# A change to a kernel

A Trainium2 kernel in raw Bass. Each change is traced through the code before it is run; then its result is given, and at the end why.

## The inputs

From the reference program:

~~~python
kernel_name = 'mk_seq_preln_d1_jaxref_r8_37d413'
~~~

The reference program's inputs, by name, type and shape:

~~~text
L0_attn_x: float32 [16, 256, 128]
L0_attn_W_in: float32 [128, 256]
L0_attn_b_in: float32 [256]
L0_attn_W_gate: float32 [128, 256]
L0_attn_b_gate: float32 [256]
L0_attn_conv_w: float32 [256, 1, 4]
L0_attn_conv_b: float32 [256]
L0_attn_A_log: float32 [256, 16]
L0_attn_D_skip: float32 [256]
L0_attn_W_delta: float32 [256, 256]
L0_attn_b_delta: float32 [256]
L0_attn_W_B: float32 [256, 16]
L0_attn_W_C: float32 [256, 16]
L0_attn_W_out: float32 [256, 128]
L0_attn_b_out: float32 [128]
L0_ffn_Wqkv: float32 [6, 128, 3072]
L0_ffn_q_scale: float32 [6, 64]
L0_ffn_k_scale: float32 [6, 64]
L0_ffn_Wo: float32 [6, 1024, 128]
L0_ffn_ln_g: float32 [6, 128]
L0_ffn_ln_b: float32 [6, 128]
L0_ffn_W1: float32 [6, 128, 682]
L0_ffn_b1: float32 [6, 682]
L0_ffn_W2: float32 [6, 341, 128]
L0_ffn_b2: float32 [6, 128]
~~~

## The kernel

This version passes the check below. Parts that the changes do not touch are left out, as marked.

~~~python
import concourse.bass as bass
from concourse import mybir
from contextlib import ExitStack
BATCH, SEQ, DIM = 16, 256, 128
TOKENS = BATCH * SEQ
P = 128
GROUP = 512
GROUPS = TOKENS // GROUP
SEQ_PER_GROUP = GROUP // SEQ
CHUNKS = SEQ // P
D_INNER, D_STATE, CONV = 256, 16, 4
MT = D_INNER // P
DEPTH, HEADS, HEAD, WINDOW = 6, 16, 64, 32
INNER = HEADS * HEAD
HALF = HEAD // 2
PAIRS = HEADS // 2
HID = int(DIM * 4 * 2 / 3)
HT = [(m * P, min(P, HID - m * P)) for m in range((HID + P - 1) // P)]
NHT = len(HT)
NLN = 4
SPAN = 2 * WINDOW
STEPS = 2
STEP_PAIRS = PAIRS // STEPS
STEP_HEADS = 2 * STEP_PAIRS
UNITS = 4
STEP_COLS = INNER // STEPS
V_BUF = 4
TS_BUF = 4
LAYER = BATCH * UNITS
PER_GROUP = SEQ_PER_GROUP * UNITS
LAG_TURN, LAG_V, LAG_SHIFT = 2, 3, 4
LAG_SCORES, LAG_SUM, LAG_PTURN, LAG_VALUES, LAG_OUT, LAG_ADD = 6, 7, 8, 9, 10, 11
LAG_STAGE, LAG_MEAN, LAG_VAR, LAG_NORMED = 17, 19, 21, 22
LAG_UP, LAG_DOWN = (23, 25, 27), 29
TURN = 32
FINAL = {67: 0, 68: 1, 69: 2, 70: 3, 71: 4, 74: 5, 80: 6, 86: 7}
def layer_slots(e, body):
    for k in range(TURN):
        body(0, k)
    with e.Fori(0, DEPTH - 1) as l:
        for k in range(TURN, TURN + LAYER):
            body(l, k)
    for k in range(TURN, max(FINAL) + 1):
        body(DEPTH - 1, k)
def final_at(l, k):
    return FINAL.get(k) if isinstance(l, int) and l == DEPTH - 1 else None
def unit_at(l, k, lag):
    t = k - lag
    if t < 0 or isinstance(l, int) and t >= LAYER:
        return None
    return l * LAYER + t, l * BATCH + t // UNITS, t // UNITS % 2, t % UNITS // 2, t % 2
def step_at(l, k, lag):
    t = k - lag
    if t < 0 or t % 2 or isinstance(l, int) and t >= LAYER:
        return None
    return l * (BATCH * STEPS) + t // 2, l * BATCH + t // UNITS, t // UNITS % 2, t // 2 % STEPS, t // 2
def v_at(l, k):
    t = k - LAG_V
    if t < 0 or isinstance(l, int) and t >= LAYER:
        return None
    return l * LAYER + t, t // UNITS % 2, t % 2, l * (BATCH * STEPS) + t // 2, t // 2, t // 2 % STEPS
def group_at(l, k, lag):
    t = k - lag
    if t < 0 or t % PER_GROUP or isinstance(l, int) and t >= LAYER:
        return None
    return t // PER_GROUP % GROUPS, l * GROUPS + t // PER_GROUP
LN_SCALE = float(2 ** 32)
NORM_FLOOR = 1e-24
LN_EPS = 1e-5
MASKED = -3.0e38
EXP_LN_SET = "natural_log_exp_and_others"
def build(nc, t, out):
    f32, bf16 = mybir.dt.float32, mybir.dt.bfloat16
    ALU, ACT, AX = mybir.AluOpType, mybir.ActivationFunctionType, mybir.AxisListType
    ctx = ExitStack()
    with ctx:
        def sb(name, shape, dt=f32):
            return ctx.enter_context(nc.sbuf_tensor(name, shape, dt))
        credit = {}
        def sem(name, credits=0):
            s = ctx.enter_context(nc.semaphore(name))
            credit[name] = credits
            return (s, credits)
        def item(e, s, n):
            e.wait_ge(s[0], n + (1 + s[1]))
        def slot(e, s, n):
            e.wait_ge(s[0], n + 1)
        def give_credits(e, sems):
            for s in sems:
                e.sem_inc(s[0], s[1])
# ... lines 91 to 104 left out
        NPAR = 3 + 2 * NHT
# ... lines 106 to 122 left out
        ARENA = 30976
        arena = sb("arena", [P, ARENA])
        at = [0]
        def cut(cols):
            a = arena[:, at[0]:at[0] + cols]
            at[0] += cols
            assert at[0] <= ARENA, at[0]
            return a
        kT = [cut(PAIRS * (WINDOW + SEQ)).rearrange("p (a t) -> p a t", a=PAIRS) for _ in range(2)]
        vs = [cut(CHUNKS * STEP_COLS).rearrange("p (c n) -> p c n", c=CHUNKS) for _ in range(V_BUF)]
# ... lines 133 to 143 left out
        def gl(n, m):
            return (hid_last[1][:, :], xnT[:, (n + GROUPS // 2) % GROUPS * GROUP:(n + GROUPS // 2) % GROUPS * GROUP + GROUP], hid_last[0][:, :])[m]
        at[0] = attention_at
        for buffers in (xc, sq2, rstd):
# ... lines 148 to 153 left out
        NDA, NH_BUF, NHC = 2, 4, 4
# ... lines 155 to 157 left out
        w_delta = cut(MT * D_INNER).rearrange("p (k n) -> p k n", k=MT)
        w_bc = cut(MT * P).rearrange("p (k n) -> p k n", k=MT)
        w_out = cut(MT * DIM).rearrange("p (k n) -> p k n", k=MT)
        conv_w = cut(MT * CONV).rearrange("p (m k) -> p m k", m=MT)
        mpar = cut(8 * MT).rearrange("p (m k) -> p m k", m=MT)
        a_neg = cut(MT * D_STATE).rearrange("p (m n) -> p m n", m=MT)
        sel = cut(2 * D_STATE * P // 2).bitcast(bf16).rearrange("p (n m) -> p n m", n=2 * D_STATE)
        assert at[0] <= ffn_at
        at[0] = ffn_at
        cacc, zabs, zexp, zpos, delta, dx, gated = ([cut(GROUP) for _ in range(MT)] for _ in range(7))
        zlog = zexp
        dbx = [cut(GROUP) for _ in range(NH_BUF)]
        hst = [cut(GROUP) for _ in range(NHC)]
        c_sb = [x.rearrange("p s t -> p (s t)")[:, 0:GROUP] for x in xz]
        hc = cacc + [cut(GROUP) for _ in range(NHC - MT)]
        r1 = cut(GROUP)
        r2 = cut(GROUP)
        bc_parts = cut(GROUP // 2).bitcast(bf16)
        pxc, psq, prstd = (cut(GROUP) for _ in range(3))
        sgate = [xT, xnT]
        QK = ctx.enter_context(nc.psum_tensor("qk", [P, INNER], f32))
        VOB = ctx.enter_context(nc.psum_tensor("vob", [P, 512], f32))
        TRB = ctx.enter_context(nc.psum_tensor("trb", [P, 512], f32))
        SC = ctx.enter_context(nc.psum_tensor("sc", [P, 2 * 512], f32))
        OB = ctx.enter_context(nc.psum_tensor("ob", [P, 2 * 512], f32))
        bank = [QK[:, 0:512], QK[:, 512:1024], VOB[:, :], TRB[:, :], SC[:, 0:512], SC[:, 512:1024], OB[:, 0:512], OB[:, 512:1024]]
        dA = [bank[2][:, :], bank[3][:, :]]
        const_in = sem("const_in")
        lpar_in = sem("lpar_in")
        cleared = sem("cleared")
        ident_in = sem("ident_in")
        x_in = [sem(f"x_in{g}") for g in range(GROUPS)]
        x_turned = sem("x_turned")
        x_kept = sem("x_kept")
        ln_in = sem("ln_in")
        ln_mean = sem("ln_mean")
        ln_xc = sem("ln_xc", NLN)
        ln_sq = sem("ln_sq")
        ln_var = sem("ln_var")
        ln_log = sem("ln_log", NLN)
        ln_rstd = sem("ln_rstd")
        ln_aff = sem("ln_aff")
        ln_out = sem("ln_out", NLN)
        in_done = sem("in_done")
        in_used = [sem(f"in_used{n}", 1) for n in range(2 * MT)]
        conv_step = sem("conv_step")
        conv_done = sem("conv_done", MT)
        act_done = sem("act_done", MT)
        sg_done = sem("sg_done")
        a_done = sem("a_done")
        d_done = sem("d_done")
        z_abs = sem("z_abs")
        z_exp = sem("z_exp")
        z_log = sem("z_log")
        z_pos = sem("z_pos")
        delta_done = sem("delta_done")
        dx_done = sem("dx_done")
        bc_done = sem("bc_done")
        bc_step = sem("bc_step")
        bc_split = sem("bc_split", 1)
        b_ready = sem("b_ready")
        c_ready = sem("c_ready")
        dA_done = sem("dA_done")
        dA_clear = sem("dA_clear")
        dbx_done = sem("dbx_done", MT)
        scan_done = sem("scan_done", NDA)
        c_kept = sem("c_kept", 1)
        hc0_done = sem("hc0_done", 2)
        hc1_done = sem("hc1_done", 2)
        y_step = sem("y_step", NHC)
        y_skip = sem("y_skip", MT)
        g_done = sem("g_done")
        mo_done = sem("mo_done", 1)
        mo_used = sem("mo_used", 1)
        p_mean = sem("p_mean")
        p_xc = sem("p_xc")
        p_sq = sem("p_sq")
        p_var = sem("p_var")
        p_log = sem("p_log", 1)
        p_rstd = sem("p_rstd")
        p_out = sem("p_out", 1)
        wqkv_in = [sem(f"wqkv_in{n}") for n in range(3)]
        wo_in = sem("wo_in")
        w1_in = sem("w1_in")
# ... lines 242 to 251 left out
        roped = sem("roped", 2)
        summed = sem("summed", 2)
        scaled = sem("scaled", 4)
        tr_done = sem("tr_done", 2 * TS_BUF)
        tr_evac = sem("tr_evac", 1)
        vproj_done = sem("vproj_done", 2 * UNITS)
        v_ready = sem("v_ready", 1)
        vs_in = sem("vs_in")
        s_open = sem("s_open")
# ... lines 261 to 267 left out
        pt_done = sem("pt_done", 4)
        pt_evac = sem("pt_evac")
        pv_open = sem("pv_open")
        pv_done = sem("pv_done", V_BUF)
        o_evac = sem("o_evac", 2)
        wo_done = sem("wo_done", 1)
        x_added = sem("x_added")
        up_done = sem("up_done")
        gelu_done = sem("gelu_done")
        hid_done = sem("hid_done")
        y_done = sem("y_done", 1)
        x_next = sem("x_next", GROUPS)
        f_sum = sem("f_sum")
        f_turned = sem("f_turned", 2)
        f_ready = sem("f_ready", 2)
        f_out = [sem(f"f_out{u}") for u in range(2)]
        block = ctx.enter_context(nc.Block())
        OUT_AT, D_AT, Z_AT, BC_AT, NORM_AT = 2, 5, 9, 13, 14
        def scan_loop(e, body):
            body(0, True, False)
            with e.Fori(1, GROUPS - 1) as g:
                body(g, False, False)
            body(GROUPS - 1, False, True)
        def group_loop(e, first, last, body):
            with e.Fori(first, last) as i:
                body(i)
        def swapped(a):
            return a.rearrange("p h (s e) -> p h s e", s=2)[:, :, ::-1, :]
        B_IN, B_GATE, CONV_B, B_DELTA, D_SK, B_OUT = range(6)
        @block.sync
        def _(sp):
            small = [
                (ident16[:], t["ident16"]), (mask[:], t["mask"]),
                (base_q[:], t["rope_q"]), (base_k[:], t["rope_k"]), (sel, t["sel"]),
                (w_in, t["L0_attn_W_in"]), (w_gate, t["L0_attn_W_gate"]),
                (w_delta, t["L0_attn_W_delta"].rearrange("(k p) n -> p k n", p=P)),
                (w_out, t["L0_attn_W_out"].rearrange("(k p) n -> p k n", p=P)),
# ... lines 305 to 310 left out
            for copy in range(4):
                w = w_bc[:, :, 32 * copy:32 * copy + 32]
                small.append((w[:, :, 0:D_STATE], t["L0_attn_W_B"].rearrange("(k p) n -> p k n", p=P)))
                small.append((w[:, :, D_STATE:2 * D_STATE], t["L0_attn_W_C"].rearrange("(k p) n -> p k n", p=P)))
            x_rows = t["L0_attn_x"].rearrange("s n f -> (s n) f")
            sp.dma_start(ident[:], t["ident"]).then_inc(ident_in[0], 16)
# ... lines 317 to 332 left out
            def load_qkv(l, n):
                cols = slice(n * INNER, n * INNER + INNER)
                sp.dma_start(wqkv[:, cols], t["L0_ffn_Wqkv"][ds(l, 1), :, cols].rearrange("o p n -> p (o n)")).then_inc(wqkv_in[n][0], 16)
            def load_wo(l):
                sp.dma_start(wo[:], t["L0_ffn_Wo"][ds(l, 1), :, :].rearrange("o (a p) n -> p (o a) n", p=P)).then_inc(wo_in[0], 16)
            def load_w1(l):
                sp.dma_start(w1[:], t["L0_ffn_W1"][ds(l, 1), :, :].rearrange("o p n -> p (o n)")).then_inc(w1_in[0], 16)
            def load_w2(l):
                sp.dma_start(w2[:, 0:NHT - 1, :], t["L0_ffn_W2"][ds(l, 1), 0:(NHT - 1) * P, :].rearrange("o (a p) n -> p (o a) n", p=P)) \
                    .then_inc(w2_in[0], 16)
                h0, hn = HT[-1]
                sp.dma_start(w2[0:hn, NHT - 1:NHT, :], t["L0_ffn_W2"][ds(l, 1), h0:HID, :].rearrange("o p n -> p o n")).then_inc(w2_in[0], 16)
# ... lines 345 to 350 left out
            def transfer_slot(l, k):
# ... lines 352 to 371 left out
                if at_:
                    s, r = at_[0], at_[4] % V_BUF
                    if k > LAG_SHIFT:
                        sp.wait_ge(vs_in[0], s * 32)
                    item(sp, v_ready, s * 2 + 1)
                    sp.dma_start(vs[r][WINDOW:P], vn[r][0:P - WINDOW]).then_inc(vs_in[0], 16)
                    sp.dma_start(vs[r][0:WINDOW, 1, :], vn[r][P - WINDOW:P, 0, :]).then_inc(vs_in[0], 16)
                g = final_at(l, k)
                if g is not None:
                    item(sp, f_ready, g)
                    sp.dma_start(out_rows[g * GROUP:(g + 1) * GROUP, :].rearrange("(c p) f -> p c f", p=P), xtok[g % 2]).then_inc(f_out[g % 2][0], 16)
            layer_slots(sp, transfer_slot)
            for u in range(2):
                sp.wait_ge(f_out[u][0], 16 * (GROUPS // 2))
        N_CONST = 16 * (12 + 5 + 8)
        LAST_UNIT = DEPTH * LAYER - 1
        N_LPAR = 16 * (3 + 2 * NHT + 2)
        @block.gpsimd
        def _(pool):
            give_credits(pool, [summed, scaled, hc0_done, hc1_done])
            nc.gpsimd.memset(meanw[:], 1.0 / P)
            nc.gpsimd.memset(lpar_all[:], 0.0)
            nc.gpsimd.memset(eps[:], LN_EPS)
            nc.gpsimd.memset(w2[:, NHT - 1, :], 0.0)
            for u in range(2):
                nc.gpsimd.memset(hid_last[u][:], 0.0)
                nc.gpsimd.memset(xs[u][:, 0:1], 0.0)
            nc.gpsimd.memset(xs2[:, :, 0:1], 0.0)
            for m in range(MT):
                last = nc.gpsimd.memset(xz[m][:, :, 0:CONV - 1], 0.0)
            last.then_inc(cleared[0], 1)
            def scan_group(g):
                for n in range(D_STATE):
                    item(pool, c_kept, g * D_STATE + n)
                    for m in range(MT):
                        k = n * MT + m
                        item(pool, scan_done, g * (D_STATE * MT) + k)
                        slot(pool, y_step, g * (D_STATE * MT) + k)
                        nc.gpsimd.tensor_tensor(hc[k % NHC], hst[k % NHC], c_sb[n % 2], ALU.mult) \
                            .then_inc((hc0_done, hc1_done)[m][0], 1)
            group_loop(pool, 0, GROUPS, scan_group)
            item(pool, mo_used, GROUPS - 1)
            for u in range(2):
                nc.gpsimd.memset(kT[u][:, :, 0:WINDOW], 0.0)
            for n in range(V_BUF):
                last = nc.gpsimd.memset(vs[n][0:WINDOW, 0, :], 0.0)
            last.then_inc(cleared[0], 1)
            def add_halves(U, B, u, c, j):
                slot(pool, tr_done, U * 2 + 1)
                for h in range(2):
                    heads = slice(8 * h, 8 * h + 8)
                    item(pool, roped, U * 2 + h)
                    nc.gpsimd.tensor_tensor(ts[c * 2 + j][:, heads], tu[:, 0, heads], tu[:, 1, heads], ALU.add).then_inc(summed[0], 1)
            def scale(U, B, u, c, j):
                item(pool, summed, U * 2 + 1)
                pool.wait_ge(r_done[0], U + 1)
                for h in range(2):
                    part = ts[c * 2 + j][:, 8 * h:8 * h + 8, :]
                    nc.gpsimd.tensor_tensor(part, part, rnorm[j][:, 8 * h:8 * h + 8].unsqueeze(2).to_broadcast([P, 8, HEAD]), ALU.mult) \
                        .then_inc(scaled[0], 1)
            def normalise(s, B, u, j, n):
                pool.wait_ge(rinv_ready[0], s + 1)
                for h in range(2):
                    part = prob[n % 2][:, STEP_HEADS * h:STEP_HEADS * h + STEP_HEADS, :]
                    nc.gpsimd.tensor_tensor(part, part, rinv[n % 2][:, STEP_HEADS * h:STEP_HEADS * h + STEP_HEADS].unsqueeze(2)
                                            .to_broadcast([P, STEP_HEADS, SPAN]), ALU.mult).then_inc(normed[0], 1)
            def layer_slot(l, k):
                at_ = step_at(l, k, LAG_SUM)
                if at_:
                    normalise(*at_)
                at_ = unit_at(l, k, 0)
                if at_:
                    add_halves(*at_)
                    scale(*at_)
            layer_slots(pool, layer_slot)
        @block.scalar
        def _(act_e):
            A = nc.scalar.activation
            give_credits(act_e, [c_kept, ln_log, p_log, act_done, f_ready, v_ready, tr_evac, o_evac] + in_used)
            act_e.wait_ge(cleared[0], 1)
            act_e.preload_act_table_set(EXP_LN_SET)
            def norms_of(g0):
                for u in range(NLN):
                    item(act_e, ln_xc, g0 + u)
                    A(sq2[u], xc[u], ACT.Square).then_inc(ln_sq[0], 1)
                for u in range(NLN):
                    item(act_e, ln_var, g0 + u)
                    slot(act_e, ln_out, g0 + u)
                    A(rstd[u], bank[NLN + u][:], ACT.Ln, bias=eps[:, 0:1]).then_inc(ln_log[0], 1)
                    item(act_e, ln_log, g0 + u)
                    A(rstd[u], rstd[u], ACT.Exp, scale=-0.5).then_inc(ln_rstd[0], 1)
            group_loop(act_e, 0, GROUPS // NLN, lambda i: norms_of(i * NLN))
            def mamba_in(g):
                for m in range(MT):
                    item(act_e, in_done, g * (2 * MT) + m)
                    slot(act_e, conv_done, g * MT + m)
                    A(xz[m][:, :, CONV - 1:], bank[m].rearrange("p (s t) -> p s t", t=SEQ), ACT.Identity,
                      bias=mpar[:, m, B_IN:B_IN + 1]).then_inc(in_used[m][0], 1)
                for m in range(MT):
                    item(act_e, in_done, g * (2 * MT) + (MT + m))
                    A(sgate[m][:, ds(g * GROUP, GROUP)], bank[MT + m][:], ACT.Silu, bias=mpar[:, m, B_GATE:B_GATE + 1]) \
                        .then_inc(in_used[MT + m][0], 1)
                for m in range(MT):
                    item(act_e, conv_done, g * MT + m)
                    A(act[m][:, ds(g * GROUP, GROUP)], cacc[m], ACT.Silu).then_inc(act_done[0], 1)
            act_e.wait_ge(const_in[0], N_CONST)
            A(a_neg, a_neg, ACT.Exp).then_inc(a_done[0], 1)
# ... lines 479 to 481 left out
            def prepare(g, piece):
                step, m = divmod(piece, MT)
                if step == 0:
                    item(act_e, d_done, g * MT + m)
                    A(zabs[m], bank[6 + m][:], ACT.Abs, bias=mpar[:, m, B_DELTA:B_DELTA + 1]).then_inc(z_abs[0], 1)
                elif step == 1:
                    item(act_e, z_abs, g * MT + m)
                    A(zexp[m], zabs[m], ACT.Exp, scale=-1.0).then_inc(z_exp[0], 1)
                elif step == 2:
                    A(zpos[m], bank[6 + m][:], ACT.Relu, bias=mpar[:, m, B_DELTA:B_DELTA + 1]).then_inc(z_pos[0], 1)
                else:
                    item(act_e, z_exp, g * MT + m)
                    A(zlog[m], zexp[m], ACT.Ln, bias=1.0).then_inc(z_log[0], 1)
            def square_of(j):
                item(act_e, p_xc, j)
                A(psq, pxc, ACT.Square).then_inc(p_sq[0], 1)
            def root_of(j):
                item(act_e, p_var, j)
                slot(act_e, p_out, j)
                A(prstd, bank[7][:], ACT.Ln, bias=eps[:, 0:1]).then_inc(p_log[0], 1)
                item(act_e, p_log, j)
                A(prstd, prstd, ACT.Exp, scale=-0.5).then_inc(p_rstd[0], 1)
            def scan_group(g, first, last):
                for k in range(D_STATE * MT):
                    n, m = divmod(k, MT)
                    b = k % NDA
                    if 0 <= k - Z_AT * MT < 4 * MT and not last:
                        prepare(g + 1, k - Z_AT * MT)
                    if k < MT:
                        item(act_e, delta_done, g * MT + m)
                    act_e.wait_ge(scan_done[0], g * (D_STATE * MT) + (k + 1 if k >= NDA else NDA))
                    d3 = delta[m].rearrange("p (s t) -> p s t", t=SEQ)
                    a3 = dA[b].rearrange("p (s t) -> p s t", t=SEQ)
                    A(a3[:, :, 1:], d3[:, :, 1:], ACT.Exp, scale=a_neg[:, m, n:n + 1]).then_inc(dA_done[0], 1)
                    if m == 0:
                        item(act_e, c_ready, g * D_STATE + n)
                        slot(act_e, hc0_done, g * D_STATE + n)
                        slot(act_e, hc1_done, g * D_STATE + n)
                        A(c_sb[n % 2], bank[1][:], ACT.Copy).then_inc(c_kept[0], 1)
                    if k == NORM_AT * MT + MT - 1 and not first:
                        square_of(g + -1)
                if not first:
                    root_of(g + -1)
            item(act_e, a_done, 1)
            for piece in range(4 * MT):
                prepare(0, piece)
            item(act_e, dA_clear, NDA - 1)
            scan_loop(act_e, scan_group)
            square_of(GROUPS - 1)
            root_of(GROUPS - 1)
            def squares(U, B, u, c, j):
                slot(act_e, ssq_done, U)
                for h in range(2):
                    cols = slice(512 * h, 512 * h + 512)
                    act_e.wait_ge(proj_done[0], U * 2 + h + 1)
                    A(sq[j][:, cols], QK[:, cols], ACT.Square).then_inc(sq_ready[0], 1)
            def norms(U, B, u, c, j):
                act_e.wait_ge(ssqc_ready[0], U + 1)
                A(lnv[j][:], ssqc[j][:], ACT.Ln, scale=LN_SCALE).then_inc(ln_done[0], 1)
                act_e.wait_ge(ln_done[0], U + 1)
                slot(act_e, scaled, U * 2 + 1)
                A(rnorm[j][:], lnv[j][:], ACT.Exp, scale=-0.5).then_inc(r_done[0], 1)
            def turned(U, B, u, c, j, h):
                if h == 0:
                    slot(act_e, s_done, B * STEPS + 1)
                item(act_e, tr_done, U * 2 + h)
                at_col = c * P + (WINDOW if j else 0)
                A((qT, kT)[j][u][:, 4 * h:4 * h + 4, at_col:at_col + P], TRB.rearrange("p (a t) -> p a t", a=4), ACT.Copy) \
                    .then_inc(tr_evac[0], 1)
            def v_evac(V, n, c):
                item(act_e, vproj_done, V)
                if c == 0:
                    slot(act_e, pv_done, n[0])
                A(vn[n[1] % V_BUF][:, c, :], VOB[:, :], ACT.Copy).then_inc(v_ready[0], 1)
            def exps(s, B, u, j, n):
                item(act_e, sub_done, s)
                A(prob[n % 2], prob[n % 2], ACT.Exp).then_inc(exp_done[0], 1)
            def probs_evac(s, B, u, j, n):
                for h in range(2):
                    item(act_e, pt_done, s * 2 + h)
                    A(probT[:, h], OB[:, 512 * h:512 * h + 512].rearrange("p (a t) -> p a t", a=STEP_PAIRS), ACT.Copy).then_inc(pt_evac[0], 1)
            def out_evac(s, B, u, j, n):
                item(act_e, pv_done, s)
                slot(act_e, wo_done, s)
                for b in range(2):
                    dst = oT.rearrange("p a (c b t) -> p a c b t", c=CHUNKS, b=2)[:, :, :, b]
                    A(dst, OB[:, 512 * b:512 * b + 512].rearrange("p (a c t) -> p a c t", a=STEP_PAIRS, c=CHUNKS), ACT.Copy).then_inc(o_evac[0], 1)
            def stage_x(B, u, place, layer):
                slot(act_e, x_next, layer * GROUPS + place // SEQ_PER_GROUP)
                act_e.wait_ge(vproj_done[0], B * UNITS + UNITS)
                col = place * SEQ
                A(xs[u][0:64, :], xT[0:64, col:col + SEQ], ACT.Copy)
                A(xs[u][64:P, 1:SEQ], xT[64:P, col:col + SEQ - 1], ACT.Copy).then_inc(xs_ready[0], 1)
            def stage_norm(group, n):
                act_e.wait_ge(x_added[0], n * (SEQ_PER_GROUP * STEPS) + SEQ_PER_GROUP * STEPS)
                x3 = xT[:, group * GROUP:group * GROUP + GROUP].rearrange("p (s t) -> p s t", t=SEQ)
                A(xs2[0:64], x3[0:64], ACT.Copy)
                A(xs2[64:P, :, 1:SEQ], x3[64:P, :, 0:SEQ - 1], ACT.Copy).then_inc(ln_in[0], 1)
            def gelu(group, n, m, done, col):
                h0, hn = HT[m]
                act_e.wait_ge(up_done[0], n * (2 * NHT) + done + 1)
                if m == 0:
                    slot(act_e, y_done, n)
                A(gl(group, m)[0:hn], SC[0:hn, col:col + 512], ACT.Gelu, bias=lpar[0:hn, 3 + NHT + m:4 + NHT + m]).then_inc(gelu_done[0], 1)
            def layer_slot(l, k):
# ... lines 587 to 605 left out
                if at_:
                    item(act_e, ln_var, at_[1] + GROUPS)
                    item(act_e, ln_out, at_[1] + (GROUPS - 1))
                    A(rstd[0], bank[2][:], ACT.Ln, bias=eps[:, 0:1]).then_inc(ln_log[0], 1)
                    item(act_e, ln_log, at_[1] + GROUPS)
                    A(rstd[0], rstd[0], ACT.Exp, scale=-0.5).then_inc(ln_rstd[0], 1)
# ... lines 612 to 639 left out
            def with_final(l, k):
                layer_slot(l, k)
                g = final_at(l, k)
                if g is not None:
                    item(act_e, f_turned, g)
                    if g < 2:
                        item(act_e, summed, LAST_UNIT * 2 + 1)
                    else:
                        act_e.wait_ge(f_out[g % 2][0], g // 2 * 16)
                    A(xtok[g % 2], bank[g % 2].rearrange("p (c f) -> p c f", f=DIM), ACT.Copy).then_inc(f_ready[0], 1)
            act_e.wait_ge(cleared[0], 2)
            item(act_e, p_out, GROUPS - 1)
# ... lines 652 to 654 left out
        def _(dve):
            V = nc.vector
# ... lines 657 to 661 left out
            def plain_norm(g0, dst):
                def body(i):
                    for u in range(NLN):
                        item(dve, ln_mean, i * NLN + (g0 + u))
                        slot(dve, ln_out, i * NLN + (g0 + u))
                        V.tensor_tensor(xc[u], x1T[:, ds((i * NLN + u) * GROUP, GROUP)], bank[u][:], ALU.subtract).then_inc(ln_xc[0], 1)
                    for u in range(NLN):
                        item(dve, ln_rstd, i * NLN + (g0 + u))
                        V.tensor_tensor(dst[:, ds((i * NLN + u) * GROUP, GROUP)], xc[u], rstd[u], ALU.mult).then_inc(ln_out[0], 1)
                group_loop(dve, 0, GROUPS // NLN, body)
            item(dve, x_kept, GROUPS - 1)
            plain_norm(0, xnT)
            dve.wait_ge(const_in[0], N_CONST)
            item(dve, a_done, 0)
            V.tensor_scalar(a_neg, a_neg, -1.0, None, ALU.mult).then_inc(a_done[0], 1)
            def conv_group(g):
                for m in range(MT):
# ... lines 679 to 681 left out
                    V.tensor_scalar(c3, xz[m][:, :, CONV - 1:], conv_w[:, m, CONV - 1:CONV], mpar[:, m, CONV_B:CONV_B + 1],
                                    ALU.mult, ALU.add).then_inc(conv_step[0], 1)
                for tap in range(CONV - 2, -1, -1):
                    for m in range(MT):
# ... lines 686 to 688 left out
                        op = V.scalar_tensor_tensor(out=c3, in0=xz[m][:, :, tap:tap + SEQ], scalar=conv_w[:, m, tap:tap + 1],
                                                    in1=c3, op0=ALU.mult, op1=ALU.add)
                        op.then_inc(conv_step[0] if tap else conv_done[0], 1)
            group_loop(dve, 0, GROUPS, conv_group)
            steps = D_STATE * MT
            def inputs(g):
                cols = ds(g * GROUP, GROUP)
                item(dve, bc_done, g)
                V.tensor_copy(bc_parts, bank[6][:]).then_inc(bc_step[0], 1)
                for m in range(MT):
                    item(dve, z_log, g * MT + m)
                    item(dve, z_pos, g * MT + m)
                    V.tensor_tensor(delta[m], zpos[m], zlog[m], ALU.add).then_inc(delta_done[0], 1)
                item(dve, bc_step, g * 4)
                V.tensor_tensor(r1, bank[6][:], bc_parts, ALU.subtract).then_inc(bc_step[0], 1)
                item(dve, delta_done, g * MT)
                V.tensor_tensor(dx[0], delta[0], act[0][:, cols], ALU.mult).then_inc(dx_done[0], 1)
                item(dve, bc_step, g * 4 + 1)
                V.tensor_copy(bc_parts[32:64], r1[32:64])
                V.tensor_copy(bc_parts[64:P], r1[64:P]).then_inc(bc_step[0], 1)
                item(dve, bc_step, g * 4 + 2)
                V.tensor_tensor(r2[64:96], r1[64:96], bc_parts[64:96], ALU.subtract).then_inc(bc_step[0], 1)
                item(dve, bc_step, g * 4 + 3)
                V.tensor_copy(bc_parts[64:96], r2[64:96]).then_inc(bc_split[0], 1)
                item(dve, delta_done, g * MT + 1)
                V.tensor_tensor(dx[1], delta[1], act[1][:, cols], ALU.mult).then_inc(dx_done[0], 1)
            def gate(g):
                cols = ds(g * GROUP, GROUP)
                slot(dve, mo_done, g)
                for m in range(MT):
                    item(dve, y_step, g * steps + (steps - MT + m))
                    V.scalar_tensor_tensor(out=gated[m], in0=act[m][:, cols], scalar=mpar[:, m, D_SK:D_SK + 1], in1=bank[4 + m][:],
                                           op0=ALU.mult, op1=ALU.add).then_inc(y_skip[0], 1)
                for m in range(MT):
                    item(dve, y_skip, g * MT + m)
                    V.tensor_tensor(gated[m], gated[m], sgate[m][:, cols], ALU.mult).then_inc(g_done[0], 1)
            def add_output(g):
                cols = ds(g * GROUP, GROUP)
                item(dve, mo_done, g)
                V.scalar_tensor_tensor(out=x1T[:, cols], in0=bank[7][:], scalar=mpar[:, 0, B_OUT:B_OUT + 1], in1=x1T[:, cols],
                                       op0=ALU.add, op1=ALU.add).then_inc(mo_used[0], 1)
            def centre_output(j):
                item(dve, p_mean, j)
                item(dve, mo_used, j)
                V.tensor_tensor(pxc, x1T[:, ds(j * GROUP, GROUP)], bank[7][:], ALU.subtract).then_inc(p_xc[0], 1)
            def scale_output(j):
                item(dve, g_done, j * MT + (MT - 1))
                item(dve, p_rstd, j)
                V.tensor_tensor(xT[:, ds(j * GROUP, GROUP)], pxc, prstd, ALU.mult).then_inc(p_out[0], 1)
            def scan_group(g, first, last):
                for n in range(D_STATE):
                    if n == OUT_AT + 3 and not first:
                        add_output(g + -1)
                    if n == NORM_AT and not first:
                        centre_output(g + -1)
                    item(dve, b_ready, g * D_STATE + n)
                    for m in range(MT):
                        k = n * MT + m
                        if n == 0:
                            item(dve, dx_done, g * MT + m)
                        if k >= NH_BUF:
                            item(dve, scan_done, g * steps + (k - NH_BUF))
                        V.tensor_tensor(dbx[k % NH_BUF], dx[m], bank[0][:], ALU.mult).then_inc(dbx_done[0], 1)
                    for m in range(MT):
                        k = n * MT + m
                        item(dve, dA_done, g * steps + k)
                        item(dve, dbx_done, g * steps + k)
                        slot(dve, (hc0_done, hc1_done)[m], g * D_STATE + n)
                        V.tensor_tensor_scan(hst[k % NHC], dA[k % NDA], dbx[k % NH_BUF], 0.0, ALU.mult, ALU.add).then_inc(scan_done[0], 1)
                if not last:
                    inputs(g + 1)
                gate(g)
                if not first:
                    scale_output(g + -1)
            for n in range(NDA):
                item(dve, in_used[2 + n], GROUPS - 1)
                V.memset(dA[n].rearrange("p (s t) -> p s t", t=SEQ)[:, :, 0:1], 0.0).then_inc(dA_clear[0], 1)
            inputs(0)
            scan_loop(dve, scan_group)
            add_output(GROUPS - 1)
            centre_output(GROUPS - 1)
            scale_output(GROUPS - 1)
            def layer_table(layer, c, j):
                tab, base, sc = (tab_q, tab_k)[j], (base_q, base_k)[j], (scale_q, scale_k)[j]
                V.tensor_tensor(tab[:, c], base[:, c], sc[:, ds(layer, 1), :].to_broadcast([P, 2, HEAD]), ALU.mult).then_inc(tabs_done[0], 1)
            def rope(U, B, u, c, j):
                tab = (tab_q, tab_k)[j]
                slot(dve, summed, U * 2 + 1)
                for h in range(2):
                    heads = slice(8 * h, 8 * h + 8)
                    src = QK[:, 512 * h:512 * h + 512].rearrange("p (h e) -> p h e", h=8)
                    dve.wait_ge(sq_ready[0], U * 2 + h + 1)
                    V.tensor_tensor(tu[:, 0, heads], src, tab[:, c, 0:1, :].to_broadcast([P, 8, HEAD]), ALU.mult)
                    V.tensor_tensor(swapped(tu[:, 1, heads]), src.rearrange("p h (s e) -> p h s e", s=2),
                                    tab[:, c, 1:2, :].rearrange("p o (s e) -> p o s e", s=2).to_broadcast([P, 8, 2, HALF]),
                                    ALU.mult).then_inc(roped[0], 1)
            def square_sums(U, B, u, c, j):
                V.tensor_reduce(ssq[j][:], sq[j].rearrange("p (h e) -> p h e", h=HEADS), op=ALU.add, axis=AX.X).then_inc(ssq_done[0], 1)
                item(dve, ssq_done, U)
                V.tensor_scalar(ssqc[j][:], ssq[j][:], NORM_FLOOR, None, ALU.max).then_inc(ssqc_ready[0], 1)
            def maxima(s, B, u, j, n):
                item(dve, s_done, s)
                scores = SC[:, :].rearrange("p (h t) -> p h t", t=SPAN)
                V.reduce_max(mx[n % 2][:], scores, AX.X).then_inc(mx_done[0], 1)
                slot(dve, pt_done, s * 2 + 1)
                dve.wait_ge(mx_done[0], s + 1)
                V.tensor_tensor(prob[n % 2], scores, mx[n % 2][:, :].unsqueeze(2).to_broadcast([P, 2 * STEP_HEADS, SPAN]), ALU.subtract) \
                    .then_inc(sub_done[0], 1)
            def sums(s, B, u, j, n):
                dve.wait_ge(exp_done[0], s + 1)
                V.tensor_reduce(rsum[n % 2][:], prob[n % 2], op=ALU.add, axis=AX.X).then_inc(sum_done[0], 1)
                dve.wait_ge(sum_done[0], s + 1)
                V.reciprocal(rinv[n % 2][:], rsum[n % 2][:]).then_inc(rinv_ready[0], 1)
            def add_x(s, B, u, j, n, col):
                item(dve, wo_done, s)
                if j:
                    item(dve, x_added, s + -1)
                cols = ds(col, SEQ)
                V.tensor_tensor(xT[:, cols], VOB[:, 0:SEQ], xT[:, cols], ALU.add).then_inc(x_added[0], 1)
            def hidden(group, n, m, done, col):
                h0, hn = HT[m]
                dve.wait_ge(up_done[0], n * (2 * NHT) + done + 1)
                item(dve, gelu_done, n * NHT + m)
                V.scalar_tensor_tensor(out=gl(group, m)[0:hn], in0=SC[0:hn, col:col + 512], scalar=lpar[0:hn, 3 + m:4 + m], in1=gl(group, m)[0:hn],
                                       op0=ALU.add, op1=ALU.mult).then_inc(hid_done[0], 1)
            def add_y(group, n):
                item(dve, y_done, n)
                cols = slice(group * GROUP, group * GROUP + GROUP)
                V.scalar_tensor_tensor(out=xT[:, cols], in0=SC[:, 0:512], scalar=lpar[:, 2:3], in1=xT[:, cols], op0=ALU.add, op1=ALU.add) \
                    .then_inc(x_next[0], 1)
            def layer_slot(l, k):
# ... lines 820 to 854 left out
                if at_:
# ... lines 856 to 862 left out
                    item(dve, ln_aff, at_[1])
                    V.tensor_scalar(xnT[:, at_[0] * GROUP:at_[0] * GROUP + GROUP], xc[0], lpar[:, 1:2], None, ALU.add).then_inc(ln_out[0], 1)
            def with_final(l, k):
                layer_slot(l, k)
                g = final_at(l, k)
                if g is not None:
                    cols = slice(g * GROUP, g * GROUP + GROUP)
                    item(dve, x_next, (DEPTH - 1) * GROUPS + g)
                    item(dve, ssq_done, LAST_UNIT)
                    slot(dve, f_turned, g)
                    V.tensor_tensor(fin[g % 2], x1T[:, cols], xT[:, cols], ALU.add).then_inc(f_sum[0], 1)
            dve.wait_ge(lpar_in[0], N_LPAR)
            dve.wait_ge(cleared[0], 2)
# ... lines 876 to 881 left out
        def _(pe):
            give_credits(pe, [y_step, mo_done, vproj_done, tr_done, s_done, pt_done, pv_done, wo_done, y_done, f_turned])
            MM = nc.tensor.matmul
            def turn(out_, in_, **kw):
                k = in_.shape[0]
                return MM(out_, lhsT=in_, rhs=ident[0:k, 0:k], is_transpose=True, **kw)
# ... lines 888 to 894 left out
            def norms_of(i, g0):
                for u in range(NLN):
                    slot(pe, ln_xc, i * NLN + (g0 + u))
                    MM(bank[u][:], lhsT=meanw[:], rhs=x1T[:, ds((i * NLN + u) * GROUP, GROUP)], start=True, stop=True).then_inc(ln_mean[0], 1)
                for u in range(NLN):
                    item(pe, ln_sq, i * NLN + (g0 + u))
                    slot(pe, ln_log, i * NLN + (g0 + u))
                    MM(bank[NLN + u][:], lhsT=meanw[:], rhs=sq2[u], start=True, stop=True).then_inc(ln_var[0], 1)
            item(pe, x_kept, GROUPS - 1)
            group_loop(pe, 0, GROUPS // NLN, lambda i: norms_of(i, 0))
            def mamba_in(g):
                rhs = xnT[:, ds(g * GROUP, GROUP)]
                for n in range(2 * MT):
                    slot(pe, in_used[n], g)
                    w = (w_in, w_gate)[n // MT]
                    m = n % MT
                    MM(bank[n][:], lhsT=w[:, m * P:(m + 1) * P], rhs=rhs, start=True, stop=True).then_inc(in_done[0], 1)
            item(pe, ln_out, GROUPS - 1)
            pe.wait_ge(const_in[0], N_CONST)
            group_loop(pe, 0, GROUPS, mamba_in)
            steps = D_STATE * MT
            def delta_product(g, m, k, after=None):
                if m == 0 and k == 0:
                    slot(pe, bc_split, g)
                if m == 1 and k == 0 and after is not None:
                    item(pe, mo_used, after)
                mm = MM(bank[6 + m][:], lhsT=w_delta[:, k, m * P:(m + 1) * P], rhs=act[k][:, ds(g * GROUP, GROUP)], start=k == 0, stop=k == MT - 1)
                if k == MT - 1:
                    mm.then_inc(d_done[0], 1)
            def bc_product(g, k):
                if k == 0:
                    item(pe, z_pos, g * MT)
                mm = MM(bank[6][:], lhsT=w_bc[:, k, :], rhs=act[k][:, ds(g * GROUP, GROUP)], start=k == 0, stop=k == MT - 1)
                if k == MT - 1:
                    mm.then_inc(bc_done[0], 1)
            def output_product(g, m, after, log=None):
                if m == 0:
                    item(pe, z_pos, after * MT + 1)
                    if log is not None:
                        slot(pe, p_log, log)
                item(pe, g_done, g * MT + m)
                mm = MM(bank[7][:], lhsT=w_out[:, m, :], rhs=gated[m], start=m == 0, stop=m == MT - 1)
                if m == MT - 1:
                    mm.then_inc(mo_done[0], 1)
            def mean_of(j):
                item(pe, mo_used, j)
                MM(bank[7][:], lhsT=meanw[:], rhs=x1T[:, ds(j * GROUP, GROUP)], start=True, stop=True).then_inc(p_mean[0], 1)
            def var_of(j):
                item(pe, p_sq, j)
                MM(bank[7][:], lhsT=meanw[:], rhs=psq, start=True, stop=True).then_inc(p_var[0], 1)
            def scan_group(g, first, last):
                def spread_b(n):
                    pe.wait_ge(dbx_done[0], g * steps + (n + 1) * MT)
                    MM(bank[0][:], lhsT=sel[:, n, :], rhs=bc_parts, start=True, stop=True).then_inc(b_ready[0], 1)
                def spread_c(n):
                    slot(pe, c_kept, g * D_STATE + n)
                    MM(bank[1][:], lhsT=sel[:, D_STATE + n, :], rhs=bc_parts, start=True, stop=True).then_inc(c_ready[0], 1)
                item(pe, bc_split, g)
                spread_b(0)
                spread_c(0)
                for n in range(D_STATE + 1):
                    if n + 1 < D_STATE:
                        spread_b(n + 1)
                    for m in range(MT):
                        k = (n - 1) * MT + m
                        if k >= 0:
                            item(pe, (hc0_done, hc1_done)[m], g * D_STATE + (n - 1))
                            if n == 1:
                                slot(pe, y_skip, g * MT + m)
                            MM(bank[4 + m][:], lhsT=ident[:], rhs=hc[k % NHC], start=n == 1, stop=n == D_STATE).then_inc(y_step[0], 1)
                    if n + 1 < D_STATE:
                        spread_c(n + 1)
                    if 0 <= n - OUT_AT < MT and not first:
                        output_product(g + -1, n - OUT_AT, g, g + -1)
                    if 0 <= n - D_AT < MT * MT and not last:
                        delta_product(g + 1, (n - D_AT) // MT, (n - D_AT) % MT, None if first else g + -1)
                    if 0 <= n - BC_AT < MT and not last:
                        bc_product(g + 1, n - BC_AT)
                    if n == NORM_AT - 1 and not first:
                        if not last:
                            item(pe, z_pos, (g + 1) * MT + 1)
                        mean_of(g + -1)
                    if n == NORM_AT + 1 and not first:
                        var_of(g + -1)
            item(pe, act_done, GROUPS * MT - 1)
            for n in range(2 * MT):
                item(pe, in_used[n], GROUPS - 1)
            for m in range(MT):
                for k in range(MT):
# ... lines 984 to 992 left out
            def transposes(U, B, u, c, j, h):
                slot(pe, tr_evac, U * 2 + h)
                item(pe, scaled, U * 2 + h)
                for a in range(4):
                    last = turn(TRB[:, a * P:(a + 1) * P], ts[c * 2 + j][:, 8 * h + 2 * a:8 * h + 2 * a + 2, :].rearrange("p h e -> p (h e)"),
                                start=True, stop=True)
                last.then_inc(tr_done[0], 1)
            def unit(U, B, u, c, j):
                if c == 0 and j == 0:
                    pe.wait_ge(xs_ready[0], B + 1)
                for h in range(2):
                    slot(pe, roped, U * 2 + h)
                    col = j * INNER + h * 512
                    MM(QK[:, 512 * h:512 * h + 512], lhsT=xs[u][:, c * P:(c + 1) * P], rhs=wqkv[:, col:col + 512], start=True, stop=True) \
                        .then_inc(proj_done[0], 1)
            def v_unit(V, u, c, j):
                slot(pe, v_ready, V)
                col = 2 * INNER + j * STEP_COLS
                MM(VOB[:, :], lhsT=xs[u][:, c * P:(c + 1) * P], rhs=wqkv[:, col:col + STEP_COLS], start=True, stop=True).then_inc(vproj_done[0], 1)
            def windows():
                for b in range(2):
                    for g in range(4):
                        yield b, g, g // 2 * P + b * SPAN + g % 2 * WINDOW
# ... lines 1016 to 1040 left out
            def probs_turn(s, B, u, j, n):
                slot(pe, o_evac, s * 2 + 1)
                for h in range(2):
                    pe.wait_ge(normed[0], s * 2 + h + 1)
                    for a in range(STEP_PAIRS):
                        src = prob[n % 2][:, (h * STEP_PAIRS + a) * 2:(h * STEP_PAIRS + a) * 2 + 2, :].rearrange("p b t -> p (b t)")
                        last = turn(OB[:, 512 * h + a * P:512 * h + a * P + P], src, start=True, stop=True)
                    last.then_inc(pt_done[0], 1)
# ... lines 1049 to 1061 left out
            def project(s, B, u, j, n):
                pe.wait_ge(o_evac[0], s * 2 + 2 + o_evac[1])
                for a in range(STEP_PAIRS):
                    last = MM(VOB[:, 0:SEQ], lhsT=wo[:, STEP_PAIRS * j + a, :], rhs=oT[:, a, :], start=a == 0, stop=a == STEP_PAIRS - 1)
                last.then_inc(wo_done[0], 1)
# ... lines 1067 to 1082 left out
            def down_product(group, n, scored):
                if scored:
                    item(pe, sub_done, scored[0])
                pe.wait_ge(hid_done[0], n * NHT + NHT)
                for m in range(NHT):
                    last = MM(SC[:, 0:512], lhsT=w2[:, m, :], rhs=gl(group, m), start=m == 0, stop=m == NHT - 1)
                last.then_inc(y_done[0], 1)
# ... lines 1090 to 1162 left out
            def with_final(l, k):
                layer_slot(l, k)
                g = final_at(l, k)
                if g is not None:
                    item(pe, f_sum, g)
                    item(pe, roped, LAST_UNIT * 2 + 1)
                    slot(pe, f_ready, g)
                    for c in range(GROUP // P):
                        last = turn(bank[g % 2][:, c * P:(c + 1) * P], fin[g % 2][:, c * P:(c + 1) * P], start=True, stop=True)
                    last.then_inc(f_turned[0], 1)
            layer_slots(pe, with_final)
_NAMES = ['L0_attn_x', 'L0_attn_W_in', 'L0_attn_b_in', 'L0_attn_W_gate', 'L0_attn_b_gate', 'L0_attn_conv_w',
# ... lines 1175 to 1204 left out
def kernel(**inputs):
# ... lines 1206 to 1212 left out
    for name, a in given.items():
        arrays["in_" + name] = a
        aps[name] = nc.dram_tensor("in_" + name, a.shape, mybir.dt.from_np(a.dtype), kind="ExternalInput").ap()
    out = nc.dram_tensor("out", (BATCH, SEQ, DIM), mybir.dt.float32, kind="ExternalOutput").ap()
# ... lines 1217 to 1220 left out
~~~

## The check

Each version is built for the chip and then run in the instruction-level simulator with its race detector on. The run must end, and the outputs must be finite and agree with the reference within bounds. A version can fail by a data race, a semaphore race, a deadlock, NaN or inf, wrong values, a read of memory that it has not written, or a refusal by the build. The simulator fills memory that was never written with NaN and refuses most reads of bytes that still belong to an earlier tile.

## Change 1, to the kernel above

~~~diff
--- before.py
+++ after.py
@@ -173,6 +173,7 @@
         r1 = cut(GROUP)
         r2 = cut(GROUP)
         bc_parts = cut(GROUP // 2).bitcast(bf16)
+        b_sb = cut(GROUP)
         pxc, psq, prstd = (cut(GROUP) for _ in range(3))
         sgate = [xT, xnT]
         QK = ctx.enter_context(nc.psum_tensor("qk", [P, INNER], f32))
@@ -220,6 +221,8 @@
         dA_done = sem("dA_done")
         dA_clear = sem("dA_clear")
         dbx_done = sem("dbx_done", MT)
+        b_kept = sem("b_kept", 1)
+        dbx_pool = sem("dbx_pool", 1)
         scan_done = sem("scan_done", NDA)
         c_kept = sem("c_kept", 1)
         hc0_done = sem("hc0_done", 2)
@@ -283,6 +286,10 @@
         f_out = [sem(f"f_out{u}") for u in range(2)]
         block = ctx.enter_context(nc.Block())
         OUT_AT, D_AT, Z_AT, BC_AT, NORM_AT = 2, 5, 9, 13, 14
+        PAIR = 2 * MT - 1
+        PRODUCTS = D_STATE // 2 * PAIR
+        def products(n):
+            return n // 2 * PAIR + (PAIR if n % 2 else MT)
         def scan_loop(e, body):
             body(0, True, False)
             with e.Fori(1, GROUPS - 1) as g:
@@ -388,7 +395,7 @@
         N_LPAR = 16 * (3 + 2 * NHT + 2)
         @block.gpsimd
         def _(pool):
-            give_credits(pool, [summed, scaled, hc0_done, hc1_done])
+            give_credits(pool, [dbx_pool, summed, scaled, hc0_done, hc1_done])
             nc.gpsimd.memset(meanw[:], 1.0 / P)
             nc.gpsimd.memset(lpar_all[:], 0.0)
             nc.gpsimd.memset(eps[:], LN_EPS)
@@ -402,6 +409,12 @@
             last.then_inc(cleared[0], 1)
             def scan_group(g):
                 for n in range(D_STATE):
+                    if n % 2:
+                        k = n * MT + MT - 1
+                        item(pool, b_kept, g * (D_STATE // 2) + n // 2)
+                        item(pool, dx_done, g * MT + (MT - 1))
+                        item(pool, scan_done, g * (D_STATE * MT) + (k - NH_BUF)) if k >= NH_BUF else None
+                        nc.gpsimd.tensor_tensor(dbx[k % NH_BUF], dx[MT - 1], b_sb, ALU.mult).then_inc(dbx_pool[0], 1)
                     item(pool, c_kept, g * D_STATE + n)
                     for m in range(MT):
                         k = n * MT + m
@@ -447,7 +460,7 @@
         @block.scalar
         def _(act_e):
             A = nc.scalar.activation
-            give_credits(act_e, [c_kept, ln_log, p_log, act_done, f_ready, v_ready, tr_evac, o_evac] + in_used)
+            give_credits(act_e, [b_kept, c_kept, ln_log, p_log, act_done, f_ready, v_ready, tr_evac, o_evac] + in_used)
             act_e.wait_ge(cleared[0], 1)
             act_e.preload_act_table_set(EXP_LN_SET)
             def norms_of(g0):
@@ -513,6 +526,10 @@
                     d3 = delta[m].rearrange("p (s t) -> p s t", t=SEQ)
                     a3 = dA[b].rearrange("p (s t) -> p s t", t=SEQ)
                     A(a3[:, :, 1:], d3[:, :, 1:], ACT.Exp, scale=a_neg[:, m, n:n + 1]).then_inc(dA_done[0], 1)
+                    if m == 0 and n % 2:
+                        item(act_e, dbx_done, g * PRODUCTS + (products(n) - 1))
+                        slot(act_e, dbx_pool, g * (D_STATE // 2) + n // 2)
+                        A(b_sb, bank[0][:], ACT.Copy).then_inc(b_kept[0], 1)
                     if m == 0:
                         item(act_e, c_ready, g * D_STATE + n)
                         slot(act_e, hc0_done, g * D_STATE + n)
@@ -727,6 +744,24 @@
                 item(dve, mo_done, g)
                 V.scalar_tensor_tensor(out=x1T[:, cols], in0=bank[7][:], scalar=mpar[:, 0, B_OUT:B_OUT + 1], in1=x1T[:, cols],
                                        op0=ALU.add, op1=ALU.add).then_inc(mo_used[0], 1)
+            def products_of(g, n, halves):
+                item(dve, b_ready, g * D_STATE + n)
+                for m in halves:
+                    k = n * MT + m
+                    if n == 0:
+                        item(dve, dx_done, g * MT + m)
+                    if k >= NH_BUF:
+                        item(dve, scan_done, g * steps + (k - NH_BUF))
+                    V.tensor_tensor(dbx[k % NH_BUF], dx[m], bank[0][:], ALU.mult).then_inc(dbx_done[0], 1)
+            def scan_of(g, n, m):
+                k = n * MT + m
+                item(dve, dA_done, g * steps + k)
+                if n % 2 and m:
+                    item(dve, dbx_pool, g * (D_STATE // 2) + n // 2)
+                else:
+                    item(dve, dbx_done, g * PRODUCTS + (products(n) - (MT - m if n % 2 == 0 else 1)))
+                slot(dve, (hc0_done, hc1_done)[m], g * D_STATE + n)
+                V.tensor_tensor_scan(hst[k % NHC], dA[k % NDA], dbx[k % NH_BUF], 0.0, ALU.mult, ALU.add).then_inc(scan_done[0], 1)
             def centre_output(j):
                 item(dve, p_mean, j)
                 item(dve, mo_used, j)
@@ -741,20 +776,19 @@
                         add_output(g + -1)
                     if n == NORM_AT and not first:
                         centre_output(g + -1)
-                    item(dve, b_ready, g * D_STATE + n)
-                    for m in range(MT):
-                        k = n * MT + m
-                        if n == 0:
-                            item(dve, dx_done, g * MT + m)
-                        if k >= NH_BUF:
-                            item(dve, scan_done, g * steps + (k - NH_BUF))
-                        V.tensor_tensor(dbx[k % NH_BUF], dx[m], bank[0][:], ALU.mult).then_inc(dbx_done[0], 1)
-                    for m in range(MT):
-                        k = n * MT + m
-                        item(dve, dA_done, g * steps + k)
-                        item(dve, dbx_done, g * steps + k)
-                        slot(dve, (hc0_done, hc1_done)[m], g * D_STATE + n)
-                        V.tensor_tensor_scan(hst[k % NHC], dA[k % NDA], dbx[k % NH_BUF], 0.0, ALU.mult, ALU.add).then_inc(scan_done[0], 1)
+                    if n % 2 == 0 and n:
+                        products_of(g, n, range(MT))
+                        scan_of(g, n - 1, MT - 1)
+                        for m in range(MT):
+                            scan_of(g, n, m)
+                    elif n % 2:
+                        products_of(g, n, range(MT - 1))
+                        scan_of(g, n, 0)
+                    else:
+                        products_of(g, n, range(MT))
+                        for m in range(MT):
+                            scan_of(g, n, m)
+                scan_of(g, D_STATE - 1, MT - 1)
                 if not last:
                     inputs(g + 1)
                 gate(g)
@@ -944,7 +978,9 @@
                 MM(bank[7][:], lhsT=meanw[:], rhs=psq, start=True, stop=True).then_inc(p_var[0], 1)
             def scan_group(g, first, last):
                 def spread_b(n):
-                    pe.wait_ge(dbx_done[0], g * steps + (n + 1) * MT)
+                    pe.wait_ge(dbx_done[0], g * PRODUCTS + (products(n - 1) if n else 0) + MT)
+                    if n:
+                        pe.wait_ge(b_kept[0], g * (D_STATE // 2) + n // 2 + 1)
                     MM(bank[0][:], lhsT=sel[:, n, :], rhs=bc_parts, start=True, stop=True).then_inc(b_ready[0], 1)
                 def spread_c(n):
                     slot(pe, c_kept, g * D_STATE + n)
~~~

### Trace

1. Hunks in order.
 - Arena: `b_sb = cut(GROUP)`, 512 fp32 columns, moves `pxc`, `psq`, `prstd` up by 2 KiB per partition.
 - Semaphores: `b_kept` and `dbx_pool`, one credit each.
 - Constants: `PAIR` = 3, `PRODUCTS` = 24, `products(n)`.
 - Pool: credits for `dbx_pool`; for odd n, the product of half 1 into `dbx[k % 4]`.
 - ACT: credits for `b_kept`; for odd n, a copy of `bank[0]` into `b_sb`.
 - DVE: `products_of` and `scan_of` defined, loop reordered, with the odd half-1 scan moved later.
 - PE: new waits in `spread_b`.

2. Counts. `products(0..5)` = 2, 3, 5, 6, 8, 9 and `products(15)` = 24. DVE makes two products for each even n and one for each odd n: 8*2 + 8*1 = 24 = `PRODUCTS`. `dbx_done` keeps its 2 credits. In `scan_of`, n = 0 gives indices 0 and 1, n = 1 half 0 gives 2, n = 2 gives 3 and 4, and n = 15 half 0 gives 23. Each is the index of the product it needs. The numbering agrees.

3. Scan order. n = 0: scans 0, 1. n = 1: product 2, scan 2. n = 2: products 4, 5, then scans 3, 4, 5. n = 3: product 6, scan 6. n = 4: products 8, 9, then scans 7, 8, 9. n = 15: product 30, scan 30, and after the loop scan 31. `scan_done` therefore still counts scans in ascending k, so the waits of ACT on `dA` and of Pool on `hst` keep their meaning. Products 4 and 5 wait for scans 0 and 1, product 8 for scan 4; all are issued earlier.

4. Does PE overwrite `bank[0]` while ACT or DVE reads it? `spread_b(1)` waits `dbx_done` >= 4, both n = 0 products, and `b_kept` >= 1, the credit. `spread_b(2)` waits `dbx_done` >= 5, product 2, and `b_kept` >= 2, the first real copy. `spread_b(3)` waits 7 and 2; `spread_b(4)` waits 8 and 3. ACT copies n = 1 only after `item(act_e, dbx_done, ... products(1) - 1)`, value 5, so DVE has finished its read. The Trainium skill's PSUM page says that two engines on one bank and quadrant collide even when both only read; here that wait separates the readers. The following DVE read needs `b_ready(2)`, which follows `b_kept`.

5. `spread_b(0)` of the next group lacks a `b_kept` wait. Could it overtake the n = 15 copy? Before it stands `item(pe, bc_split, g)`. `bc_split` comes from `inputs(g)`, which DVE reaches after `scan_of(g-1, 15, 1)` has waited for the eighth Pool product, and that product waited for `b_kept`. The chain covers the ACT read.

6. `b_sb` lifetime. Pool waits `b_kept` >= 2 before its first read. ACT's second copy waits `dbx_pool` >= 2, credit plus the first product. In group 1, n = 1, ACT waits >= 9, credit plus eight products. Every read follows its write and every rewrite follows the read.

7. `dbx` on Pool. k = 3, 7, ..., 31 always selects `dbx[3]`. For k = 7, `item(pool, scan_done, ...)` waits scan 3, the previous reader. For k = 3 of a new group there is no such wait; the reader is scan 31 of the old group. Pool already waited for it in its last `hc` product, `item(pool, scan_done, g * 32 + 31)`. DVE's scan waits `dbx_pool` index n//2, value index + 2, before reading.

8. `dx[1]` is now read by Pool. First read: `dx_done` >= 2g + 2, both halves written. Next rewrite is in `inputs(g + 1)`, after `scan_of(g, 15, 1)` waited for Pool's last product. `bc_parts` is rewritten only after `bc_done`, whose matmul PE issues after `spread_c(15)` in iteration 14; the skill's TensorE page says matmuls complete in program order.

9. Is there a cycle? Group 0, n = 1: PE has issued `spread_b(1)` and `spread_c(1)`; DVE makes product 2; ACT does exp 2 (needs scan 0), copies B, then copies C. The C copy of n = 0 needed only `c_ready` and `hc` credits. Pool finishes `hc` 0 and 1, waits `b_kept`, makes product 3. PE's `spread_b(2)` waits only for that copy, DVE gets products 4, 5, then scan 3. ACT exp 5 needs scan 3, exp 4 needs scan 2: satisfied in that order.
 Middle, n = 7: ACT's copy needs exp 14 (scan 12, made in DVE's n = 6 pass), product 14 and Pool's product for n = 5. Pool reaches n = 7 after `hc` of n = 6, which needs scan 13 and `y` of n = 4; PE issued that in iteration 5. No return edge appears.

10. Side work placed before a delayed scan. At n = 14 `centre_output` precedes scan 27. It waits `p_mean`, issued by PE in iteration 13 after `spread_b(14)`, `y` of n = 12 and `spread_c(14)`. These need the B and C copies of n = 13, at ACT k = 26, which need scan 24 and product 26 rather than scan 27. ACT's `square_of` sits at k = 29, after exp 29 which needs scan 27, and scan 27 follows `centre_output`; PE reads the square only in iteration 15. At n = 5 no scan is pending before `add_output`. The last trip ends with scan 31, whose Pool product needs the k = 30 copy and product 30. It drains.

11. Legality. Pool's product uses SBUF operands only, as the GPSIMD page demands; ACT does the PSUM read. Both halves have the shape [128, 512]. Closed.

12. Space. From `ffn_at`: 7168 + 2048 + 2048 + 1024 + 1024 + 256 + 512 + 1536 = 15616 columns. The assert needs `ffn_at` <= 15360. The lines that set `ffn_at` are left out, so the total cannot be formed. This remains open.

13. The moved `pxc`, `psq`, `prstd` and new `b_sb`: Pool clears `kT` and `vs` early, after `mo_used`, but those occupy columns 0 to 8703. ACT waits the last `p_out` before layer work, and Pool's and PE's first layer units follow ACT's staging. The remaining overlays sit in left-out lines.

14. Weighing. Every printed count, order and buffer reuse closes. The riskiest new access is ACT's read of `bank[0]` between DVE's read and PE's rewrite, closed by `item(act_e, dbx_done, ...)` against DVE's read, by `pe.wait_ge(b_kept[0], ...)` against the rewrite and, across groups, by `bc_split`. The residual risk is the arena assert, since 512 columns were added without raising `ARENA`. The forecast is a pass, with a build refusal as the alternative.

Verdict before the run: it passes the check (chance of passing: 71 in 100).

### Result

The version passed the check.

## Why change 1 passed

A near version failed with a data race:

~~~text
PsumBankConflict: PSUM bank conflict (core 0): Activation READ(qk) and the earlier DVE READ(qk) both use PSUM bank 0, partitions 0-31, and nothing orders them: the earlier instruction is DVE instruction #106 and engine Activation is only synchronized with DVE instructions through #104.
Prior Instruction I-8820 : DVE TensorTensor wait:S[b_ready]>=2 out=[dt.float32@arena_set+23040:[[30976, 128], [1, 512]]] in=[dt.float32@arena_set+19968:[[30976, 128], [1, 512]], dt.float32@qk_set:[[1024, 128], [1, 512]]] op=AluOpType.mult  update:S[dbx_done]++1
[cut]
~~~

From that version to this one:

~~~diff
--- before.py
+++ after.py
@@ -528,5 +528,5 @@
                     A(a3[:, :, 1:], d3[:, :, 1:], ACT.Exp, scale=a_neg[:, m, n:n + 1]).then_inc(dA_done[0], 1)
                     if m == 0 and n % 2:
-                        item(act_e, b_ready, g * D_STATE + n)
+                        item(act_e, dbx_done, g * PRODUCTS + (products(n) - 1))
                         slot(act_e, dbx_pool, g * (D_STATE // 2) + n // 2)
                         A(b_sb, bank[0][:], ACT.Copy).then_inc(b_kept[0], 1)
~~~

The place most likely to break is ACT's new read of PSUM bank 0. DVE also reads that bank, for product 2 of n = 1, and both reads follow the same B matmul.

The line that keeps them apart is `item(act_e, dbx_done, g * PRODUCTS + (products(n) - 1))`. In group 0 at n = 1 it waits for `dbx_done` >= 5, two credits and products 0 to 2, so DVE's read has completed. PE rewrites the bank only after `pe.wait_ge(b_kept[0], g * (D_STATE // 2) + n // 2 + 1)`. For the next group's `spread_b(0)`, the `bc_split` chain covers it.

The near version waited for `item(act_e, b_ready, g * D_STATE + n)` instead. That count says only that the matmul has written, and the same increment releases DVE. The message names the pair: Activation READ(qk) against DVE I-8820, which has `wait:S[b_ready]>=2`, reads `qk` and writes arena column 23040.

The rule comes from the message and from the Trainium skill's PSUM page, which agree: two engines on one bank and quadrant collide, reads against reads included. Before the change ACT did not read bank 0 in the scan loop.

On a chip. No chip run of this version is shown, and a pass in the simulator leaves that open.

The trace in hindsight. Step 4 decided it: it named the ACT and DVE reads of `bank[0]` and the wait that separates them, the pair that the near version's message names.

Step 9 is false in "waits only for that copy": `spread_b(2)` also waits for `dbx_done` >= 5, as step 4 states. The copy already implies that count, so nothing changes.

Step 12 left the space open because the lines setting `ffn_at` are left out. The message closes it: `dbx[2]` at column 23040 lies 8192 past `ffn_at`, giving 14848, and `dx[0]` at 19968 agrees. Adding 15616 gives 30464, under 30976. Step 13 rested partly on left-out overlays; the pass shows no fault there in the simulator.

To carry over. When a second engine gains a read of a PSUM bank, check that its wait counts the first reader's completion and not merely the matmul that releases both, and that the next matmul into the bank waits for both readers.
